# A change to a kernel

A Trainium2 kernel in Tile for eight cores. Each change is traced through the code before it is run; then its result is given, and at the end why.

## The inputs

From the reference program:

~~~python
kernel_name = 'mk_decoder_preln_d1_seqx_r4_df42ec'
~~~

The reference program's inputs, by name, type and shape, before any split over the cores:

~~~text
x: bfloat16 [32, 128, 256]
ctx_1024: bfloat16 [32, 128, 256]
L0_attn_Wq: bfloat16 [256, 256]
L0_attn_Wk: bfloat16 [256, 256]
L0_attn_Wv: bfloat16 [256, 256]
L0_attn_Wo: bfloat16 [256, 256]
L0_xattn_Wi_w: bfloat16 [8, 768]
L0_xattn_Wi_b: bfloat16 [8]
L0_xattn_Wf_w: bfloat16 [8, 768]
L0_xattn_Wf_b: bfloat16 [8]
L0_xattn_gn_w: bfloat16 [256]
L0_xattn_gn_b: bfloat16 [256]
L0_ffn_router_w: bfloat16 [256, 16]
L0_ffn_router_b: bfloat16 [16]
L0_ffn_w1: bfloat16 [16, 256, 512]
L0_ffn_b1: bfloat16 [16, 512]
L0_ffn_w2: bfloat16 [16, 512, 256]
L0_ffn_b2: bfloat16 [16, 256]
~~~

## The kernel

This version passes the check below. Parts that the changes do not touch are left out, as marked.

~~~python
import contextlib
import math
import concourse.bass as bass
import concourse.tile as tile
from concourse import mybir
BF = mybir.dt.bfloat16
F32 = mybir.dt.float32
ACT = mybir.ActivationFunctionType
OP = mybir.AluOpType
AX = mybir.AxisListType
NB = 4
D = 256
H = 8
HD = 32
E = 16
INNER = 512
TAU = HD ** 0.5
NEG = -1.0e30
CAP = 256
NS = 1024
NT = NS // 128
WARM = 640.0
YW = 2 * CAP + NS
def input_shard_spec():
    ax = ("core_a", "core_b", "hbm")
    return {"x": (ax, None, None), "ctx_1024": (ax, None, None)}
def kernel(tc, ins, outs):
# ... lines 28 to 35 left out
    ):
        front = contextlib.ExitStack()
        fp = front.enter_context(tc.sbuf_pool(name="front", bufs=1))
        fs = front.enter_context(tc.sbuf_pool(name="fwork", bufs=2))
# ... lines 40 to 42 left out
        def ptile(shape, dt, name, p=0):
            return banks[p].tile(shape, dt, tag="f", name=name)
        vcopy = nc.vector.tensor_copy
        acopy = nc.scalar.copy
        PR = range(2)
        BI = range(2)
        x_sb = fp.tile([128, NB, D], BF, name="x_sb")
        ctx_sb = fp.tile([128, NB, D], BF, name="ctx_sb")
        wrow = fp.tile([128, 4, 2, D], BF, name="wrow")
# ... lines 52 to 59 left out
        grow = fp.tile([8, 2, 768], BF, name="grow")
        nc.sync.dma_start(out=grow[:, 0, :], in_=ins["L0_xattn_Wi_w"][:, :])
        nc.sync.dma_start(out=grow[:, 1, :], in_=ins["L0_xattn_Wf_w"][:, :])
        brow8 = cp.tile([2, 8], BF, name="brow8")
# ... lines 64 to 66 left out
        gnw = fp.tile([128, D], BF, name="gnw")
        gnb = fp.tile([128, D], BF, name="gnb")
        nc.sync.dma_start(out=gnb[:], in_=ins["L0_xattn_gn_b"][:].partition_broadcast(128))
        nc.sync.dma_start(out=gnw[:], in_=ins["L0_xattn_gn_w"][:].partition_broadcast(128))
        rb = cp.tile([128, E], BF, name="rb")
        nc.sync.dma_start(out=rb[:], in_=ins["L0_ffn_router_b"][:].partition_broadcast(128))
        rw = cp.tile([128, 2, E], BF, name="rw")
        nc.sync.dma_start(out=rw[:], in_=ins["L0_ffn_router_w"][:].rearrange("(k p) e -> p k e", p=128))
        b1row = cp.tile([64, 128], BF, name="b1row")
        nc.sync.dma_start(out=b1row[:], in_=ins["L0_ffn_b1"][:].rearrange("e (m p) -> (e m) p", p=128))
        b2sb = cp.tile([128, D], BF, name="b2sb")
        w1 = wp.tile([128, E, 2, INNER], BF, name="w1")
        w2 = wp.tile([128, E, 4, D], BF, name="w2")
        PE_, ACT_, DVE_ = mybir.EngineType.PE, mybir.EngineType.Activation, mybir.EngineType.DVE
        warm = cp.tile([128, 512], BF, name="warm")
        nc.vector.memset(warm[:], 0.0)
        wps = wpool.tile([128, 512], F32, name="wps")
        def fill(n, after=None):
            with tc.high_priority(offset=-400):
                for _ in range(n):
                    mm = nc.tensor.matmul(wps[:], lhsT=warm[:, 0:128], rhs=warm[:], start=True, stop=True)
                    if after is not None:
                        tc.add_manual_dep(mm.ins, after.ins.name, mybir.DependencyInfo(mybir.DependencyClass.Sync, mybir.DependencyReason.DATA), reason="a late filler")
        fill(7)
        nc.scalar.preload_act_table_set("natural_log_exp_and_others")
        epsT = cp.tile([128, 1], F32, name="epsT")
        nc.vector.memset(epsT[:], 1e-5)
        lnT = cp.tile([128, 1], F32, name="lnT")
        nc.vector.memset(lnT[:], math.log(TAU))
        ones = fp.tile([64, 128], F32, name="ones")
        nc.vector.memset(ones[:], 1.0)
        gpad = fp.tile([128, 2, 2, 6, 64], BF, name="gpad")
        nc.vector.memset(gpad[:], 0.0)
        ctxM = [fp.tile([128, 2, 4, 2, 128], BF, name=f"ctxM{p}") for p in PR]
        nc.vector.memset(ctxM[0][:, 0], 0.0)
        ident = cp.tile([128, 128], BF, name="ident")
# ... lines 103 to 109 left out
        bmask = fp.tile([128, 2, 8, 16], BF, name="bmask")
# ... lines 111 to 113 left out
        cblk = fp.tile([128, 4, 32], BF, name="cblk")
# ... lines 115 to 118 left out
        iden3 = fp.tile([128, 2, 4, 8], BF, name="iden3")
        nc.gpsimd.memset(iden3[:], 0.0)
        nc.gpsimd.affine_select(out=iden3[:], in_=iden3[:], compare_op=OP.not_equal, fill=1.0, base=0, pattern=[[-32, 2], [-8, 4], [-1, 8]], channel_multiplier=1)
        brow = cp.tile([2, 8, 8], BF, name="brow")
        identf = fp.tile([64, 64], F32, name="identf")
        cmask = fp.tile([128, 128], BF, name="cmask")
        sel1 = fp.tile([128, 2, 8], BF, name="sel1")
        seln = fp.tile([128, 2, 8], BF, name="seln")
        gsp = [[fp.tile([128, 128], BF, name=f"{n}{p}") for n in "gm"] for p in PR]
        pm = fp.tile([64, 2], F32, name="pm")
        pmc = fp.tile([64, 4], F32, name="pmc")
        def const1():
            nc.gpsimd.tensor_copy(brow[:], brow8[:].unsqueeze(1).to_broadcast([2, 8, 8]))
            nc.gpsimd.tensor_tensor(out=sel1[:], in0=iden3[:, :, 0, :], in1=iden3[:, :, 1, :], op=OP.add)
            nc.gpsimd.tensor_tensor(out=sel1[:], in0=sel1[:], in1=iden3[:, :, 2, :], op=OP.add)
            nc.gpsimd.tensor_scalar(seln[:], sel1[:], -1.0, None, op0=OP.mult)
            nc.gpsimd.memset(cmask[:], 0.0)
            nc.gpsimd.affine_select(out=cmask[:], in_=cmask[:], compare_op=OP.is_ge, fill=NEG, base=0, pattern=[[1, 128]], channel_multiplier=-1)
            nc.gpsimd.tensor_copy(identf[:], ident[0:64, 0:64])
            for p in PR:
                for t in gsp[p]:
                    nc.gpsimd.memset(t[64:128], 0.0)
                nc.gpsimd.memset(vaug[p][:, :, :, HD:HD + 2], 1.0)
        def const2():
            nc.vector.tensor_reduce(out=pmc[:], in_=iden3[0:64].rearrange("p b c h -> p c b h"), axis=AX.XY, op=OP.add)
            nc.vector.tensor_scalar(pm[:, 0:1], pmc[:, 0:1], -1.0, None, op0=OP.add)
            nc.vector.tensor_scalar(pm[:, 1:2], pmc[:, 2:3], -1.0, None, op0=OP.mult)
        rt = {}
        def route_const():
            i1 = fp.tile([128, CAP], F32, name="i1")
# ... lines 149 to 166 left out
        def slot_const():
            nc.gpsimd.iota(rt["iotaS"][:], pattern=[[1, NS]], base=0, channel_multiplier=0, allow_small_or_imprecise_dtypes=True)
            nc.gpsimd.memset(S1[0][64:128], 0.0)
            nc.gpsimd.iota(S1[0][64:65], pattern=[[128, NT], [0, 128]], base=0, channel_multiplier=0, allow_small_or_imprecise_dtypes=True)
            nc.gpsimd.iota(S1[0][96:97], pattern=[[0, NT], [1, 128]], base=1, channel_multiplier=0, allow_small_or_imprecise_dtypes=True)
            nc.sync.dma_start(out=S1[1][64:128], in_=S1[0][64:128])
        lgx = [kp.tile([128, 2, E + 4], F32, name=f"lgx{p}") for p in PR]
        mkx = [kp.tile([128, 2, E], BF, name=f"mkx{p}") for p in PR]
        wx = [kp.tile([128, 2, E + 1], BF, name=f"wx{p}") for p in PR]
        gx = [kp.tile([128, 2, E + 1], BF, name=f"gx{p}") for p in PR]
        tg = [kp.tile([128, 2, 128], BF, name=f"tg{p}") for p in PR]
        wgt = [kp.tile([128, CAP], BF, name=f"wgt{p}") for p in PR]
        S1 = [kp.tile([128, NS], BF, name=f"S1{p}") for p in PR]
        offc = [kp.tile([64, 1], F32, name=f"offc{p}") for p in PR]
        cnt = [kp.tile([1, 3, E], mybir.dt.int32, name=f"cnt{p}") for p in PR]
        wf = [kp.tile([128, 2, E], F32, name=f"wf{p}") for p in PR]
        obf = kp.tile([128, NB, D], BF, name="obf")
        x2 = kp.tile([128, NB, D], F32, name="x2")
        hn = kp.tile([128, NB, D], BF, name="hn")
        rt["iotaS"] = cp.tile([64, NS], F32, name="iotaS")
        rt["iota1"] = cp.tile([128, CAP], BF, name="iota1")
        rt["onesB"] = cp.tile([128, 128], BF, name="onesB")
        rt["onesE"] = cp.tile([128, E], F32, name="onesE")
        rt["triS"] = cp.tile([128, 128], BF, name="triS")
        rt["rep16"] = cp.tile([64, E], F32, name="rep16")
        rt["nhalf"] = cp.tile([128, 16], F32, name="nhalf")
        rt["ebase"] = cp.tile([128, 2, E], F32, name="ebase")
        WT = fp.tile([128, 4, 2, D], BF, name="WT")
        vaug = [fp.tile([128, 2, H, HD + 2], BF, name=f"vaug{p}") for p in PR]
        ctxT = [fp.tile([128, 2, 2, 128], BF, name=f"ctxT{p}") for p in PR]
        gbias = cp.tile([64, 2], F32, name="gbias")
        b1T = cp.tile([128, 64], F32, name="b1T")
        def wtrans(i, eng):
            pt = ptile([128, 2, 2, 128], BF, "pt")
            for kd in range(2):
                for g in range(2):
                    nc.tensor.transpose(pt[:, kd, g], wrow[:, i, g, kd * 128:(kd + 1) * 128], ident[:])
            eng(WT[:, i].rearrange("p k d -> p (k d)"), pt[:].rearrange("p k g o -> p (k g o)"))
        def rstd(var, n, bias=None, scale=1.0, tag="ln"):
            ln = fs.tile([128, n], F32, tag=tag + "l", name="ln")
            nc.scalar.activation(ln[:], var, ACT.Ln, bias=(bias if bias is not None else 0.0), scale=scale)
            rs = fs.tile([128, n], F32, tag=tag + "r", name="rs")
            nc.scalar.activation(rs[:], ln[:], ACT.Exp, scale=-0.5)
            return rs
        def stats(src, mv, tag):
            st = fs.tile([128, 6], F32, tag="st" + tag, name="st", bufs=4)
            nc.vector.bn_stats(out=st[:], in_=src)
            nc.vector.bn_aggr(out=mv, in_=st[:])
        def transp(src, dst, eng, p):
            pt = ptile([128, 2, 2, 128], BF, "pt", p)
            for bi in BI:
                for k in range(2):
                    nc.tensor.transpose(pt[:, k, bi], src[:, bi, k * 128:(k + 1) * 128], ident[:])
            eng(dst, pt[:])
        def ctx_t(p):
            transp(ctx_sb[:, 2 * p:2 * p + 2], ctxT[p][:], acopy, p)
        def ctx_m(p):
            for q in range(4):
                nc.gpsimd.tensor_copy(ctxM[p][32 * q:32 * q + 32, :, q], ctxT[p][32 * q:32 * q + 32])
        def ctx_v(p):
            cv = ptile([128, 2, 2, 128], F32, "cv", p)
            for bi in BI:
                for k in range(2):
                    nc.tensor.matmul(cv[:, bi, k], lhsT=ctxT[p][:, k, bi], rhs=cblk[:].rearrange("p a c -> p (a c)"), start=(bi == 0 and k == 0), stop=(bi == 1 and k == 1))
            acopy(vaug[p][:, :, :, 0:HD], cv[:].rearrange("p b k (h d) -> p b (k h) d", d=HD))
        def gate_w():
            pt = ptile([128, 2, 6, 8], BF, "pt")
            for g in range(2):
                for c6 in range(6):
                    nc.tensor.transpose(pt[:, g, c6], grow[:, g, c6 * 128:(c6 + 1) * 128], ident[0:8, 0:8])
            gts8 = fs.tile([128, 2, 6, 8], BF, tag="gts8", name="gts8", bufs=1)
            acopy(gts8[:], pt[:])
            for g in range(2):
                for bi in BI:
                    (vcopy if bi else acopy)(gpad[:, g, bi, :, 32 * bi:32 * bi + 32].rearrange("p c (r h) -> p c r h", h=8), gts8[:, g].unsqueeze(2).to_broadcast([128, 6, 4, 8]))
            pt = ptile([128, 128], BF, "pt")
            nc.tensor.transpose(pt[:, 0:64], b1row[:], ident[0:64, 0:64])
            nc.tensor.transpose(pt[0:64, 64:66], brow[:].rearrange("o a h -> o (a h)"), ident[0:2, 0:2])
            acopy(b1T[:], pt[:, 0:64])
            acopy(gbias[:], pt[0:64, 64:66])
        st = [{} for _ in PR]
        def s_ln1(p):
            w = st[p]
            mv = fs.tile([128, 2, 2], F32, tag="mv1", name="mv1")
            for bi in BI:
                stats(x_sb[:, 2 * p + bi, :], mv[:, bi], "1")
            rs = rstd(mv[:, :, 1], 2, bias=epsT[:], tag="ln1")
            yield
            xn = fs.tile([128, 2, D], BF, tag="xn", name="xn")
            for bi in BI:
                nc.vector.tensor_scalar(xn[:, bi], x_sb[:, 2 * p + bi, :], mv[:, bi, 0:1], rs[:, bi:bi + 1], op0=OP.subtract, op1=OP.mult)
            yield
            w["xnT"] = fp.tile([128, 2, 2, 128], BF, name=f"xnT{p}")
            transp(xn, w["xnT"][:], vcopy, p)
            yield
        def s_qk(p):
            w = st[p]
            w["qks"] = fs.tile([128, 2, 2, D], BF, tag="qks", name="qks")
            for bi in BI:
                qk = ptile([128, 2, D], F32, "qk", p)
                for k in range(2):
                    nc.tensor.matmul(qk[:], lhsT=w["xnT"][:, k, bi], rhs=WT[:, 0:2, k, :], start=(k == 0), stop=(k == 1))
                (acopy if bi == 0 else vcopy)(w["qks"][:, bi], qk[:])
            yield
        def s_z(p):
            w = st[p]
            z = ptile([128, 2, 2, 128], F32, "z", p)
            nc.tensor.matmul(z[:], lhsT=ident[:], rhs=bmask[:].rearrange("p g a c -> p (g a c)").unsqueeze(1).to_broadcast([128, 2, 256]), start=True, stop=False)
            for bi in BI:
                for g in range(2):
                    nc.tensor.matmul(z[:, bi, g], lhsT=w["qks"][:, bi, 1, g * 128:(g + 1) * 128], rhs=w["qks"][:, bi, 0, g * 128:(g + 1) * 128], start=False, stop=(bi == 1 and g == 1))
            nm = fs.tile([128, 2, 2], F32, tag="nm", name="nm")
            nc.vector.tensor_reduce(out=nm[:], in_=z[:], axis=AX.X, op=OP.max)
            nms = fs.tile([128, 2, 2], F32, tag="nms", name="nms")
            nc.vector.tensor_scalar(nms[:], nm[:], -0.25, None, op0=OP.mult)
            yield
            w["P"] = fs.tile([128, 2, 2, 128], BF, tag="P", name="P")
            ssum = fs.tile([128, 2, 2], F32, tag="ssum", name="ssum")
            for bi in BI:
                for g in range(2):
                    nc.scalar.activation(w["P"][:, bi, g], z[:, bi, g], ACT.Exp, bias=nms[:, bi, g:g + 1], scale=0.25, accum_out=ssum[:, g, bi:bi + 1])
            vt = ptile([128, 2, 2, 128], F32, "vt", p)
            for g in range(2):
                for k in range(2):
                    nc.tensor.matmul(vt[:, g], lhsT=WT[:, 2, k, g * 128:(g + 1) * 128], rhs=w["xnT"][:, k], start=(g == 0 and k == 0), stop=(g == 1 and k == 1))
            yield
            rsum = fs.tile([128, 2, 2], F32, tag="rsum", name="rsum")
            nc.vector.reciprocal(rsum[:], ssum[:])
            w["vts"] = fs.tile([128, 2, 2, 128], BF, tag="vts", name="vts")
            nc.vector.tensor_tensor(out=w["vts"][:], in0=vt[:], in1=rsum[:].unsqueeze(3).to_broadcast([128, 2, 2, 128]), op=OP.mult)
            yield
        def s_ot(p):
            w = st[p]
            ot = ptile([128, 2, 2, 128], F32, "ot", p)
            for g in range(2):
                for bi in BI:
                    nc.tensor.matmul(ot[:, g, bi], lhsT=w["P"][:, bi, g], rhs=w["vts"][:, g, bi], start=(g == 0 and bi == 0), stop=(g == 1 and bi == 1))
            ots = fs.tile([128, 2, 2, 128], BF, tag="ots", name="ots")
            acopy(ots[:], ot[:])
            yield
            yy = ptile([128, 2, D], F32, "yy", p)
            for bi in BI:
                for g in range(2):
                    nc.tensor.matmul(yy[:, bi], lhsT=ots[:, g, bi], rhs=WT[:, 3, g, :], start=(bi == 0 and g == 0), stop=(bi == 1 and g == 1))
            bs = slice(2 * p, 2 * p + 2)
            w["x1"] = fp.tile([128, 2, D], F32, name=f"x1{p}")
            nc.vector.tensor_tensor(out=w["x1"][:], in0=yy[:], in1=x_sb[:, bs], op=OP.add)
            yield
        def s_ln2(p):
            w = st[p]
            mv = fs.tile([128, 2, 2], F32, tag="mv2", name="mv2")
            for bi in BI:
                stats(w["x1"][:, bi], mv[:, bi], "2")
            rs = rstd(mv[:, :, 1], 2, bias=epsT[:], tag="ln2")
            yield
            qn = fs.tile([128, 2, D], BF, tag="qn", name="qn")
            for bi in BI:
                i_ = nc.vector.tensor_scalar(qn[:, bi], w["x1"][:, bi], mv[:, bi, 0:1], rs[:, bi:bi + 1], op0=OP.subtract, op1=OP.mult)
                fill(2, i_)
            yield
            w["qnT"] = fp.tile([128, 2, 2, 128], BF, name=f"qnT{p}")
            transp(qn, w["qnT"][:], vcopy, p)
            nc.gpsimd.tensor_tensor(out=w["x1"][:], in0=w["x1"][:], in1=gnb[:].unsqueeze(1).to_broadcast([128, 2, D]), op=OP.add)
            yield
        def s_gi(p):
            w = st[p]
            w["gi"] = ptile([128, 2, 256], F32, "gi", p)
            for g in range(2):
                for bi in BI:
                    for c6 in range(2, 6):
                        nc.tensor.matmul(w["gi"][0:64, g, 0:128], lhsT=gpad[:, g, bi, c6, :], rhs=ctxT[p][:, c6 % 2, bi, :], start=(g == 0 and bi == 0 and c6 == 2), stop=False)
        def s_gates(p):
            w = st[p]
            gi = w["gi"]
            for g in (1, 0):
                for bi in BI:
                    for c6 in range(2):
                        nc.tensor.matmul(gi[0:64, g, 0:128], lhsT=gpad[:, g, bi, c6, :], rhs=w["qnT"][:, c6, bi], start=False, stop=(g == 0 and bi == 1 and c6 == 1))
            gif, gii = gi[0:64, 1, 0:128], gi[0:64, 0, 0:128]
            R = 64
            def t_(nme, dt=F32):
                return fs.tile([R, 128], dt, tag=nme, name=nme, bufs=1)
# ... lines 349 to 352 left out
            fm = t_("fm")
            nc.vector.tensor_scalar(fm[:], gif, gbias[:, 1:2], 0.0, op0=OP.add, op1=OP.min)
            yield
            ls = t_("ls")
            i_ = nc.vector.tensor_tensor(out=ls[:], in0=fm[:], in1=fa[:], op=OP.subtract)
            fill(3, i_)
            cs = t_("cs")
            i_ = nc.vector.tensor_tensor_scan(out=cs[:], data0=ones[:], data1=ls[:], initial=0.0, op0=OP.mult, op1=OP.add)
            fill(2, i_)
            ng = t_("ng")
            i_ = nc.vector.scalar_tensor_tensor(out=ng[:], in0=cs[:], scalar=gbias[:, 0:1], in1=gii, op0=OP.subtract, op1=OP.subtract)
            fill(2, i_)
            nmx = t_("nmx")
            i_ = nc.vector.tensor_tensor_scan(out=nmx[:], data0=ones[:], data1=ng[:], initial=3.0e38, op0=OP.mult, op1=OP.min)
            fill(3, i_)
            yield
            def split(src, nme, dst, eng):
                hi = t_(nme + "hi", BF)
                eng(hi[:], src[:])
                yield
                t = t_(nme + "t")
                nc.vector.scalar_tensor_tensor(out=t[:], in0=hi[:], scalar=pm[:, 0:1], in1=src[:], op0=OP.mult, op1=OP.add)
                u = t_(nme + "u", BF)
                eng(u[:], t[:])
                yield
                nc.vector.scalar_tensor_tensor(out=dst, in0=u[:], scalar=pm[:, 1:2], in1=t[:], op0=OP.mult, op1=OP.add)
            sg = split(ng, "g", gsp[p][0][0:64], acopy if p == 0 else nc.gpsimd.tensor_copy)
            sm_ = split(nmx, "m", gsp[p][1][0:64], vcopy)
            for _ in range(2):
                next(sg)
                next(sm_)
            dd = t_("dd")
            (nc.vector if p == 0 else nc.gpsimd).tensor_tensor(out=dd[:], in0=nmx[:], in1=cs[:], op=OP.subtract)
            for g in (sm_, sg):
                for _ in g:
                    pass
            yield
            dtp = ptile([128, R], F32, "dtp", p)
            nc.tensor.transpose(dtp[:], dd[:], identf[:])
            w["emT"] = fs.tile([128, 2, 8], F32, tag="em", name="em")
            nc.scalar.activation(w["emT"][:], dtp[:].rearrange("p (b c h) -> p b c h", b=2, c=4)[:, :, 0, :], ACT.Exp, bias=lnT[:])
            yield
        def s_xa(p):
            w = st[p]
            gs, ms = gsp[p]
            work = [(bi, hh) for bi in BI for hh in range(2)]
            eps, cts, num = {}, {}, {}
            w["numS"] = fp.tile([128, 2, H, HD + 2], F32, name=f"numS{p}")
            def ep_mm(bi, hh):
                ep = ptile([128, 4, 128], F32, "ep", p)
                nc.tensor.matmul(ep[:], lhsT=ident[:], rhs=cmask[:].unsqueeze(1).to_broadcast([128, 4, 128]), start=True, stop=False)
                nc.tensor.matmul(ep[:], lhsT=gs[:], rhs=seln[:, bi, hh * 4:hh * 4 + 4].unsqueeze(2).to_broadcast([128, 4, 128]), start=False, stop=False)
                for q in range(4):
                    nc.tensor.matmul(ep[:, q], lhsT=sel1[:, bi, hh * 4 + q:hh * 4 + q + 1].to_broadcast([128, 128]), rhs=ms[:], start=False, stop=(q == 3))
                dm = fs.tile([128, 4, 128], BF, tag="dm", name="dm", bufs=3)
                nc.scalar.activation(dm[:], ep[:], ACT.Exp)
                w["dm"] = dm
                eps[(bi, hh)] = dm
            def st_mm(bi, hh):
                s_ = ptile([128, 4, 128], F32, "stp", p)
                for q in range(4):
                    nc.tensor.matmul(s_[:, q], lhsT=ctxM[p][:, hh, q, bi, :], rhs=w["qnT"][:, hh, bi], start=True, stop=True)
                ct = fs.tile([128, 4, 128], BF, tag="ct", name="ct", bufs=3)
                nc.vector.tensor_tensor(out=ct[:], in0=s_[:], in1=eps.pop((bi, hh))[:], op=OP.mult)
                cts[(bi, hh)] = ct
            def num_mm(bi, hh):
                if hh == 0:
                    numt = ptile([128, 2, 256], F32, "num", p)
                    num[bi] = numt[:].rearrange("p a b -> p (a b)")[:, 0:H * (HD + 2)].rearrange("p (h d) -> p h d", h=H)
                ct = cts.pop((bi, hh))
                for q in range(4):
                    nc.tensor.matmul(num[bi][:, hh * 4 + q], lhsT=ct[:, q], rhs=vaug[p][:, bi, hh * 4 + q, :], start=True, stop=True)
                if hh == 1:
                    acopy(w["numS"][:, bi], num.pop(bi))
            for i in range(len(work) + 2):
                if i < len(work):
                    ep_mm(*work[i])
                if 1 <= i <= len(work):
                    st_mm(*work[i - 1])
                if i >= 2:
                    num_mm(*work[i - 2])
                yield
        def s_norm(p):
            w = st[p]
            late = p == 1
            bs = slice(2 * p, 2 * p + 2)
            num, dn = w["numS"][:, :, :, 0:HD], w["numS"][:, :, :, HD]
            sq = fs.tile([128, 2, H, HD], F32, tag="sq", name="sq", bufs=1)
            nc.scalar.activation(sq[:], num, ACT.Square)
            den = fs.tile([128, 2, H], F32, tag="den", name="den")
            nc.vector.scalar_tensor_tensor(out=den[:], in0=dn, scalar=-1.0, in1=w["emT"][:], op0=OP.mult, op1=OP.max)
            nc.vector.tensor_tensor(out=den[:], in0=dn, in1=den[:], op=OP.max)
            nc.vector.tensor_scalar(den[:], den[:], TAU * 1e-6, (HD * 1e-5) ** 0.5, op0=OP.add, op1=OP.mult)
            n2 = fs.tile([128, 2, H], F32, tag="n2", name="n2")
            nc.vector.tensor_tensor(out=n2[:], in0=den[:], in1=den[:], op=OP.mult)
            yield
            var = fs.tile([128, 2, H], F32, tag="var", name="var")
            i_ = nc.vector.tensor_reduce(out=var[:], in_=sq[:], axis=AX.X, op=OP.add)
            fill(3 if not late else 0, i_)
            v2 = fs.tile([128, 2 * H], F32, tag="v2", name="v2")
            nc.vector.tensor_tensor(out=v2[:], in0=var[:].rearrange("p a h -> p (a h)"), in1=n2[:].rearrange("p a h -> p (a h)"), op=OP.add)
            if late:
                rs = fs.tile([128, 2 * H], F32, tag="gnr", name="rsg")
                nc.gpsimd.tensor_scalar(v2[:], v2[:], 1.0 / HD, None, op0=OP.mult)
                nc.gpsimd.tensor_tensor(out=rs[:], in0=v2[:], in1=rt["nhalf"][:], op=OP.pow)
            else:
                rs = rstd(v2[:], 2 * H, scale=1.0 / HD, tag="gn")
            yield
            t1 = fs.tile([128, 2, D], BF, tag="t1", name="t1", bufs=1)
            i_ = nc.vector.tensor_tensor(out=t1[:].rearrange("p a (h d) -> p a h d", h=H), in0=num, in1=rs[:].rearrange("p (a h) -> p a h", a=2).unsqueeze(3).to_broadcast([128, 2, H, HD]), op=OP.mult)
            fill(3 if not late else 0, i_)
            t2 = fs.tile([128, 2, D], BF, tag="t2", name="t2", bufs=1)
            i_ = nc.vector.tensor_tensor(out=t2[:], in0=t1[:], in1=gnw[:].unsqueeze(1).to_broadcast([128, 2, D]), op=OP.mult)
            fill(3 if not late else 0, i_)
            nc.gpsimd.tensor_tensor(out=x2[:, 2 * p + 1], in0=t2[:, 1], in1=w["x1"][:, 1], op=OP.add)
            nc.vector.tensor_tensor(out=x2[:, 2 * p], in0=t2[:, 0], in1=w["x1"][:, 0], op=OP.add)
            mv = fs.tile([128, 2, 2], F32, tag="mv3", name="mv3")
            stats(x2[:, 2 * p], mv[:, 0], "3")
            yield
            stats(x2[:, 2 * p + 1], mv[:, 1], "3")
            if late:
                a = fs.tile([128, 2], F32, tag="ln3l", name="a3")
                nc.gpsimd.tensor_scalar(a[:], mv[:, :, 1], 1e-5, None, op0=OP.add)
                rs = fs.tile([128, 2], F32, tag="ln3r", name="r3")
                nc.gpsimd.tensor_tensor(out=rs[:], in0=a[:], in1=rt["nhalf"][:, 0:2], op=OP.pow)
            else:
                rs = rstd(mv[:, :, 1], 2, bias=epsT[:], tag="ln3")
            yield
            for bi in BI:
                nc.vector.tensor_scalar(hn[:, 2 * p + bi], x2[:, 2 * p + bi], mv[:, bi, 0:1], rs[:, bi:bi + 1], op0=OP.subtract, op1=OP.mult)
            yield
            hnT = fs.tile([128, 2, 2, 128], BF, tag="hnT", name="hnT")
            transp(hn[:, bs], hnT[:], vcopy, p)
            yield
            rl = ptile([128, 2, E], F32, "rl", p)
            for bi in BI:
                for k in range(2):
                    nc.tensor.matmul(rl[:, bi], lhsT=hnT[:, k, bi], rhs=rw[:, k], start=(bi == 0 and k == 0), stop=(bi == 1 and k == 1))
            yield
            lg = lgx[p][:, :, 0:E]
            nc.vector.tensor_tensor(out=lg, in0=rl[:], in1=rb[:].unsqueeze(1).to_broadcast([128, 2, E]), op=OP.add)
            t8 = fs.tile([128, 2, 8], F32, tag="t8", name="t8")
            for bi in BI:
                nc.vector.max(out=t8[:, bi], in_=lgx[p][:, bi, 0:E])
            ee = fs.tile([128, 2, E], F32, tag="ee", name="ee")
            w["ee"] = ee
            nc.vector.tensor_tensor(out=ee[:], in0=lg, in1=t8[:, :, 0:1].to_broadcast([128, 2, E]), op=OP.subtract)
            if late:
                nc.gpsimd.tensor_tensor(out=ee[:], in0=rt["ebase"][:], in1=ee[:], op=OP.pow)
            else:
                nc.scalar.activation(ee[:], ee[:], ACT.Exp)
            nc.vector.memset(t8[:, :, 4:8], -3.0e38)
            lr = fs.tile([128, 2, E + 4], F32, tag="lr", name="lr")
            for bi in BI:
                nc.vector.match_replace(out=lr[:, bi], in_to_replace=t8[:, bi], in_values=lgx[p][:, bi], imm_value=3.0e38)
            mk = mkx[p][:]
            i_ = nc.vector.tensor_tensor(out=mk, in0=lg, in1=lr[:, :, 0:E], op=OP.not_equal)
            fill(3 if not late else 0, i_)
            yield
            rk = ptile([128, 3, E], F32, "rk", p)
            nc.tensor.matmul(rk[:, 2], lhsT=rt["onesB"][:], rhs=mkx[p][:, 0], start=True, stop=False)
            nc.tensor.matmul(rk[:, 2], lhsT=rt["onesB"][:], rhs=mkx[p][:, 1], start=False, stop=False)
            nc.tensor.matmul(rk[:, 0], lhsT=rt["triS"][:], rhs=mkx[p][:, 0], start=False, stop=False)
            nc.tensor.matmul(rk[:, 1], lhsT=rt["triS"][:], rhs=mkx[p][:, 1], start=False, stop=False)
            nc.tensor.matmul(rk[:, 1], lhsT=rt["onesB"][:], rhs=mkx[p][:, 0], start=False, stop=True)
            yield
            cb = rk[:, 2]
            nc.vector.tensor_scalar(cnt[p][:, 0], cb[0:1], 1.0, None, op0=OP.max)
            wc = fs.tile([1, E], F32, tag="wc", name="wc")
            nc.vector.tensor_scalar(wc[:], cb[0:1], -20.0, WARM, op0=OP.mult, op1=OP.add)
            nc.vector.tensor_scalar(cnt[p][:, 2], wc[:], 512.0, 1.0, op0=OP.min, op1=OP.max)
            i_ = nc.vector.scalar_tensor_tensor(out=wf[p][:], in0=rk[:, 0:2], scalar=1.0, in1=mk, op0=OP.add, op1=OP.mult)
            fill(3 if not late else 0, i_)
            off = fs.tile([128, E], F32, tag="off", name="off")
            nc.vector.tensor_tensor_scan(out=off[:], data0=rt["onesE"][:], data1=cb, initial=0.0, op0=OP.mult, op1=OP.add)
            i_ = nc.vector.tensor_tensor(out=off[:], in0=off[:], in1=cb, op=OP.subtract)
            fill(3 if not late else 0, i_)
            nc.vector.tensor_scalar(cnt[p][:, 1], off[0:1], float(CAP), None, op0=OP.add)
            oj = fs.tile([64, E], F32, tag="oj", name="oj")
            nc.vector.tensor_tensor(out=oj[:], in0=off[0:64], in1=rt["rep16"][:], op=OP.mult)
            nc.vector.tensor_reduce(out=offc[p][:], in_=oj[:], axis=AX.X, op=OP.add)
            for bi in BI:
                nc.vector.tensor_scalar(tg[p][:, bi, 49:64], cb[:, 0:E - 1], 2.0, None, op0=OP.mult)
            (nc.gpsimd if late else nc.vector).tensor_scalar(S1[p][0:64], rt["iotaS"][0:64], offc[p][:], None, op0=OP.is_ge)
            (nc.gpsimd if late else nc.vector).tensor_scalar(wx[p][:, :, 1:E + 1], wf[p][:], 2.0, None, op0=OP.mult)
            yield
            cc = fs.tile([128, 2, E], F32, tag="cc", name="cc")
            nc.vector.tensor_tensor(out=cc[:], in0=mk, in1=ee[:], op=OP.mult)
            cs4 = fs.tile([128, 2], F32, tag="cs4", name="cs4")
            nc.vector.tensor_reduce(out=cs4[:], in_=cc[:], axis=AX.X, op=OP.add)
            rc = fs.tile([128, 2], F32, tag="rc", name="rc")
            nc.vector.reciprocal(rc[:], cs4[:])
            nc.vector.tensor_tensor(out=gx[p][:, :, 1:E + 1], in0=cc[:], in1=rc[:].unsqueeze(2).to_broadcast([128, 2, E]), op=OP.mult)
            gd = fs.tile([128, 2, E], F32, tag="gd", name="gd")
            nc.vector.tensor_tensor(out=gd[:], in0=gx[p][:, :, 1:E + 1], in1=gx[p][:, :, 0:E], op=OP.subtract)
            nc.vector.tensor_copy(tg[p][:, :, 16:32], gd[:])
            nc.vector.tensor_tensor(out=tg[p][:, :, 32:48], in0=gd[:], in1=tg[p][:, :, 16:32], op=OP.subtract)
            (nc.gpsimd if late else nc.vector).tensor_tensor(out=tg[p][:, :, 0:E], in0=wx[p][:, :, 1:E + 1], in1=wx[p][:, :, 0:E], op=OP.subtract)
            nc.gpsimd.tensor_copy(tg[p][:, :, 80:96], gx[p][:, :, 1:E + 1])
            yield
        def pair(p):
            yield from s_ln1(p)
            yield from s_qk(p)
            yield from s_z(p)
            if p == 0:
                gate_w()
            s_gi(p)
            yield from s_ot(p)
            yield from s_ln2(p)
            yield from s_gates(p)
            yield from s_xa(p)
            if p == 0:
                yield from s_norm(p)
        side = {i: [] for i in range(64)}
        side[0] += [lambda: wtrans(0, vcopy), lambda: wtrans(1, acopy), lambda: fill(3), lambda: nc.vector.memset(ctxM[0][:, 1], 0.0)]
        side[1] += [const1]
        side[2] += [lambda: wtrans(2, acopy)]
        side[3] += [lambda: ctx_t(0), lambda: wtrans(3, acopy), const2]
        side[4] += [lambda: ctx_v(0)]
        side[5] += [lambda: ctx_m(0)]
        side[7] += [lambda: nc.gpsimd.memset(ctxM[1][:], 0.0), lambda: ctx_t(1)]
        side[9] += [lambda: ctx_v(1), lambda: ctx_m(1)]
        side[13] += [route_const]
        side[16] += [slot_const]
        A, B = pair(0), pair(1)
        for i, _ in enumerate(A):
            for f in side[i]:
                f()
        for _ in B:
            pass
        fps.close()
        mps = contextlib.ExitStack()
        pf = mps.enter_context(tc.psum_pool(name="pf", bufs=5))
        pn = mps.enter_context(tc.psum_pool(name="pn", bufs=2))
        pa = mps.enter_context(tc.psum_pool(name="pa", bufs=1))
        banks[0] = banks[1] = pf
        Lm = {}
        LT = [sp.tile([128, NT, CAP], BF, name="LT0", bufs=1), None]
        ysT = [sp.tile([128, 2, YW], BF, name="ysT0", bufs=1), None]
        every = [None, None]
        accp = {}
        def build_L(h, e):
            L = sp.tile([128, 2, CAP], BF, tag="L", name="L", bufs=6)
            for t in range(2):
                nc.vector.tensor_scalar(L[:, t], rt["iota1"][:], wf[h][:, t, e:e + 1], None, op0=OP.is_equal)
            Lm[(h, e)] = L
        def prep_T(h):
            tp = ptile([128, 2, 128], BF, "tp")
            for t in range(2):
                nc.tensor.transpose(tp[:, t], tg[h][:, t], ident[:])
            yield
            vcopy(wgt[h][:], tp[:].rearrange("p t c -> p (t c)"))
        def acc_start(h):
            accp[h] = pa.tile([128, 2, D], F32, tag="a", name="accp")
            for t in range(2):
                nc.tensor.matmul(accp[h][:, t], lhsT=wgt[h][:, t * 128:(t + 1) * 128], rhs=b2sb[:], start=(t == 0), stop=False)
        def build_LT(h, s2):
            V = ptile([128, 2, CAP], F32, "V")
            for k in range(2):
                s = 2 * s2 + k
                nc.tensor.matmul(V[:, k], lhsT=S1[h][:, s * 128:(s + 1) * 128], rhs=wgt[h][:], start=(k == 0), stop=(k == 1))
            r = sp.tile([128, 2, CAP], BF, tag="r", name="r", bufs=2)
            nc.scalar.activation(r[:], V[:], ACT.Relu)
            yield
            nc.vector.scalar_tensor_tensor(out=LT[h][:, 2 * s2:2 * s2 + 2], in0=r[:], scalar=1.5, in1=r[:], op0=OP.is_le, op1=OP.mult)
        one = {e: nc.engines[e].to_reg(1) for e in (PE_, ACT_, DVE_)}
        step = {e: [nc.engines[e].to_reg(v) for v in (2, CAP, YW)] for e in (ACT_, DVE_)}
        regs = {}
        def load_regs(h):
            _, n_pe = nc.values_load_multi_w_load_instructions(cnt[h][0:1, 0, :], engines=[PE_], min_val=1, max_val=CAP, skip_runtime_bounds_check_because="counts of a half's 256 tokens, clamped to at least 1")
            _, n_act = nc.values_load_multi_w_load_instructions(cnt[h][0:1, 0, :], engines=[ACT_], min_val=1, max_val=CAP, skip_runtime_bounds_check_because="counts of a half's 256 tokens, clamped to at least 1")
            _, n_dve = nc.values_load_multi_w_load_instructions(cnt[h][0:1, 0, :], engines=[DVE_], min_val=1, max_val=CAP, skip_runtime_bounds_check_because="counts of a half's 256 tokens, clamped to at least 1")
            _, o_y = nc.values_load_multi_w_load_instructions(cnt[h][0:1, 1, :], engines=[ACT_ if h == 0 else DVE_], min_val=CAP, max_val=CAP + NS, skip_runtime_bounds_check_because="prefix sums of the counts")
            _, f_pe = nc.values_load_multi_w_load_instructions(cnt[h][0:1, 2, :], engines=[PE_], min_val=1, max_val=512, skip_runtime_bounds_check_because="clamped to 1..512")
            regs[h] = (n_pe, n_act, n_dve, o_y, f_pe)
# ... lines 628 to 631 left out
        def stage_a(h, e):
            n_pe, n_act, n_dve, o_y, f_pe = regs[h]
            o = one[PE_]
            q = 2 * (e % 4)
            nc.tensor.move_shape([psh[q], psh[q + 1]], [[(o, n_pe[e]), (o, o), (o, o), (o, o)], [(o, f_pe[e]), (o, o), (o, o), (o, o)]])
            sm, sf = psh[q], psh[q + 1]
            xg = ptile([128, 2, CAP], F32, "xg")
            nc.tensor.matmul(xg[:].rearrange("p a c -> p (a c)").shape_from_register(sf), lhsT=ident[:], rhs=w1[:, e, 0, :].shape_from_register(sf), start=True, stop=True)
            for dc in range(2):
                for t in range(2):
                    b = 2 * h + t
                    nc.tensor.matmul(xg[:, dc].shape_from_register(sm), lhsT=hn[:, b, dc * 128:(dc + 1) * 128], rhs=Lm[(h, e)][:, t].shape_from_register(sm), start=(t == 0), stop=(t == 1))
            ye = ACT_ if h == 0 else DVE_
            q = 4 * (e % 4)
            for en, sh, n in ((DVE_, dsh, n_dve), (ACT_, ash, n_act)):
                o = one[en]
                c2, ccap, cyw = step[en]
                col = [(o, n[e]), (o, o), (o, o), (o, o)]
                pair = [(o, n[e]), (ccap, c2), (o, o), (o, o)]
                y = [[(o, n[e]), (0, c2), (ccap, c2), (o, o)], [(o, n[e]), (o_y[e], c2), (cyw, c2), (o, o)]] if en == ye else []
                own = [col] if en == ACT_ else [pair]
                nc.engines[en].move_shape(sh[q:q + 1 + len(y)], own + y)
            xgs = sp.tile([128, 2, CAP], BF, tag="xgs", name="xgs", bufs=3)
            fl = lambda t: t[:].rearrange("p a c -> p (a c)")
            nc.vector.tensor_copy(fl(xgs).shape_from_register(dsh[q]), fl(xg).shape_from_register(dsh[q]))
            ysh = (ash if h == 0 else dsh)[q + 1:q + 3]
            return dict(h=h, e=e, xgs=xgs, An=ash[q], ysh=ysh, sm=sm)
        def stage_b(w):
            h, e, sm = w["h"], w["e"], w["sm"]
            hm = sp.tile([128, 4, CAP], BF, tag="hm", name="hm", bufs=3)
            for m2 in range(2):
                hp = pn.tile([128, 2, CAP], F32, tag="n", name="hp")
# ... lines 664 to 671 left out
        def stage_c(w):
            h, e, sm, hm = w["h"], w["e"], w["sm"], w["hm"]
            yT = ptile([128, 2, CAP], F32, "yT")
            for dc in range(2):
                for m in range(4):
                    nc.tensor.matmul(yT[:, dc].shape_from_register(sm), lhsT=w2[:, e, m, dc * 128:(dc + 1) * 128], rhs=hm[:, m].shape_from_register(sm), start=(m == 0), stop=(m == 3))
            yo = ysT[h][:].rearrange("p a c -> p (a c)").shape_from_register(w["ysh"][1])
            yi = yT[:].rearrange("p a c -> p (a c)").unsqueeze(1).to_broadcast([128, YW // CAP, 2 * CAP]).shape_from_register(w["ysh"][0])
            if h == 0:
                nc.scalar.activation(yo, yi, ACT.Copy)
            else:
                nc.vector.tensor_copy(yo, yi)
        def comb(h, s):
            tr = ptile([128, 2, 128], BF, "tr")
            for dc in range(2):
                nc.tensor.transpose(tr[:, dc], ysT[h][:, dc, CAP + s * 128:CAP + (s + 1) * 128], ident[:])
            yg = sp.tile([128, D], BF, tag="yg", name="yg", bufs=4)
            (acopy if h == 1 and s % 2 else vcopy)(yg[:], tr[:].rearrange("p a c -> p (a c)"))
            yield
            for t in range(2):
                nc.tensor.matmul(accp[h][:, t], lhsT=LT[h][:, s, t * 128:(t + 1) * 128], rhs=yg[:], start=False, stop=(s == NT - 1 and t == 1))
        def fin(h, t):
            nc.vector.tensor_tensor(out=obf[:, 2 * h + t], in0=accp[h][:, t], in1=x2[:, 2 * h + t], op=OP.add)
        def send(h):
            mine = obf[:, 2 * h:2 * h + 2].rearrange("p b d -> p (b d)")
            with tc.collective(replica_groups=[list(range(8))], shared_outs=[every[h][:]], sems=1) as cc:
                (recv,) = cc.sems
                cc.remote_dma_broadcast_einops(every[h][:], mine, remote_sem=recv, repeat="R p f -> S p R f")
                cc.wait_inc(recv, 16, acquire=[every[h][:]])
            for t in range(2):
                nc.sync.dma_start(out=out[:].rearrange("(r b) s d -> s r b d", r=8)[:, :, 2 * h + t], in_=every[h][:, :, t * D:(t + 1) * D])
        with tc.manual_schedule(engines={PE_, ACT_, DVE_}):
            g0 = sp.tile([128, 1], BF, name="g0", bufs=1)
            nc.scalar.activation(g0[:], st[1]["dm"][:, 0, 0:1], ACT.Gelu, bias=st[0]["ee"][:, 0, 0:1])
            for e in range(3):
                build_L(0, e)
            load_regs(0)
            seq = [(h, e) for h in range(2) for e in range(E)]
            later = {i: [] for i in range(64)}
            later[0].append(lambda: prep_T(0))
            later[15].append(lambda: prep_T(1))
            for s in range(NT // 2):
                later[2 + s].append(lambda s=s: build_LT(0, s))
                later[17 + 3 * s].append(lambda s=s: build_LT(1, s))
            for s in range(NT):
                later[18 + s].append(lambda s=s: comb(0, s))
            nb = s_norm(1)
            ws, open_ = {}, []
            for i in range(len(seq) + 2):
                if i + 3 < len(seq):
                    build_L(*seq[i + 3])
                if i == 17:
                    acc_start(0)
                if i in (27, 28):
                    fin(0, i - 27)
                if i < len(seq):
                    ws[i] = stage_a(*seq[i])
                if 0 <= i <= 11:
                    next(nb, None)
                if i == 11:
                    load_regs(1)
                if i == 13:
                    for _ in nb:
                        pass
                    front.close()
                    back = contextlib.ExitStack()
                    lp = back.enter_context(tc.sbuf_pool(name="late", bufs=1))
                    LT[1] = lp.tile([128, NT, CAP], BF, name="LT1")
                    ysT[1] = lp.tile([128, 2, YW], BF, name="ysT1")
                    every = [lp.tile([128, 8, 2 * D], BF, name=f"every{h}") for h in range(2)]
                for g in open_:
                    for _ in g:
                        pass
                open_ = [f() for f in later[i]]
                for g in open_:
                    next(g)
                if 0 <= i - 1 < len(seq):
                    stage_b(ws[i - 1])
                if 0 <= i - 2 < len(seq):
                    stage_c(ws.pop(i - 2))
            acc_start(1)
            gs_ = []
            for s in range(NT + 2):
                if s < NT:
                    gs_.append(comb(1, s))
                    next(gs_[-1])
                if s >= 2:
                    next(gs_[s - 2], None)
            for t in range(2):
                fin(1, t)
# ... lines 762 to 766 left out
~~~

## The check

Each version is built for the chip and then run in the instruction-level simulator with its race detector on. The run must end, and the outputs must be finite and agree with the reference within bounds. A version can fail by a data race, a semaphore race, a deadlock, NaN or inf, wrong values, a read of memory that it has not written, or a refusal by the build. The simulator fills memory that was never written with NaN and refuses most reads of bytes that still belong to an earlier tile. Tile gives a tile its slot at its first write; tiles of one tag take their slots in the order in which the code first writes them, while other ready work may be reordered; a deadlock over slots is found when the kernel is built.

## Change 1, to the kernel above

~~~diff
--- before.py
+++ after.py
@@ -305,27 +305,28 @@
             acopy(ots[:], ot[:])
             yield
             yy = ptile([128, 2, D], F32, "yy", p)
+            nc.tensor.matmul(yy[:], lhsT=ident[:], rhs=x_sb[:, 2 * p:2 * p + 2], start=True, stop=False)
             for bi in BI:
                 for g in range(2):
-                    nc.tensor.matmul(yy[:, bi], lhsT=ots[:, g, bi], rhs=WT[:, 3, g, :], start=(bi == 0 and g == 0), stop=(bi == 1 and g == 1))
-            bs = slice(2 * p, 2 * p + 2)
-            w["x1"] = fp.tile([128, 2, D], F32, name=f"x1{p}")
-            nc.vector.tensor_tensor(out=w["x1"][:], in0=yy[:], in1=x_sb[:, bs], op=OP.add)
+                    nc.tensor.matmul(yy[:, bi], lhsT=ots[:, g, bi], rhs=WT[:, 3, g, :], start=False, stop=(bi == 1 and g == 1))
+            w["yy"] = yy
             yield
         def s_ln2(p):
             w = st[p]
             mv = fs.tile([128, 2, 2], F32, tag="mv2", name="mv2")
             for bi in BI:
-                stats(w["x1"][:, bi], mv[:, bi], "2")
+                stats(w["yy"][:, bi], mv[:, bi], "2")
             rs = rstd(mv[:, :, 1], 2, bias=epsT[:], tag="ln2")
             yield
             qn = fs.tile([128, 2, D], BF, tag="qn", name="qn")
             for bi in BI:
-                i_ = nc.vector.tensor_scalar(qn[:, bi], w["x1"][:, bi], mv[:, bi, 0:1], rs[:, bi:bi + 1], op0=OP.subtract, op1=OP.mult)
+                i_ = nc.vector.tensor_scalar(qn[:, bi], w["yy"][:, bi], mv[:, bi, 0:1], rs[:, bi:bi + 1], op0=OP.subtract, op1=OP.mult)
                 fill(2, i_)
             yield
             w["qnT"] = fp.tile([128, 2, 2, 128], BF, name=f"qnT{p}")
             transp(qn, w["qnT"][:], vcopy, p)
+            w["x1"] = fp.tile([128, 2, D], F32, name=f"x1{p}")
+            acopy(w["x1"][:], w.pop("yy")[:])
             nc.gpsimd.tensor_tensor(out=w["x1"][:], in0=w["x1"][:], in1=gnb[:].unsqueeze(1).to_broadcast([128, 2, D]), op=OP.add)
             yield
         def s_gi(p):
@@ -506,8 +507,7 @@
             for bi in BI:
                 nc.vector.match_replace(out=lr[:, bi], in_to_replace=t8[:, bi], in_values=lgx[p][:, bi], imm_value=3.0e38)
             mk = mkx[p][:]
-            i_ = nc.vector.tensor_tensor(out=mk, in0=lg, in1=lr[:, :, 0:E], op=OP.not_equal)
-            fill(3 if not late else 0, i_)
+            nc.vector.tensor_tensor(out=mk, in0=lg, in1=lr[:, :, 0:E], op=OP.not_equal)
             yield
             rk = ptile([128, 3, E], F32, "rk", p)
             nc.tensor.matmul(rk[:, 2], lhsT=rt["onesB"][:], rhs=mkx[p][:, 0], start=True, stop=False)
@@ -517,24 +517,24 @@
             nc.tensor.matmul(rk[:, 1], lhsT=rt["onesB"][:], rhs=mkx[p][:, 0], start=False, stop=True)
             yield
             cb = rk[:, 2]
+            nc.vector.scalar_tensor_tensor(out=wf[p][:], in0=rk[:, 0:2], scalar=1.0, in1=mk, op0=OP.add, op1=OP.mult)
             nc.vector.tensor_scalar(cnt[p][:, 0], cb[0:1], 1.0, None, op0=OP.max)
+            off = fs.tile([128, E], F32, tag="off", name="off")
+            nc.vector.tensor_tensor_scan(out=off[:], data0=rt["onesE"][:], data1=cb, initial=0.0, op0=OP.mult, op1=OP.add)
             wc = fs.tile([1, E], F32, tag="wc", name="wc")
             nc.vector.tensor_scalar(wc[:], cb[0:1], -20.0, WARM, op0=OP.mult, op1=OP.add)
+            nc.vector.tensor_tensor(out=off[:], in0=off[:], in1=cb, op=OP.subtract)
             nc.vector.tensor_scalar(cnt[p][:, 2], wc[:], 512.0, 1.0, op0=OP.min, op1=OP.max)
-            i_ = nc.vector.scalar_tensor_tensor(out=wf[p][:], in0=rk[:, 0:2], scalar=1.0, in1=mk, op0=OP.add, op1=OP.mult)
-            fill(3 if not late else 0, i_)
-            off = fs.tile([128, E], F32, tag="off", name="off")
-            nc.vector.tensor_tensor_scan(out=off[:], data0=rt["onesE"][:], data1=cb, initial=0.0, op0=OP.mult, op1=OP.add)
-            i_ = nc.vector.tensor_tensor(out=off[:], in0=off[:], in1=cb, op=OP.subtract)
-            fill(3 if not late else 0, i_)
             nc.vector.tensor_scalar(cnt[p][:, 1], off[0:1], float(CAP), None, op0=OP.add)
+            for bi in BI:
+                nc.vector.tensor_scalar(tg[p][:, bi, 49:64], cb[:, 0:E - 1], 2.0, None, op0=OP.mult)
+            yield
             oj = fs.tile([64, E], F32, tag="oj", name="oj")
             nc.vector.tensor_tensor(out=oj[:], in0=off[0:64], in1=rt["rep16"][:], op=OP.mult)
             nc.vector.tensor_reduce(out=offc[p][:], in_=oj[:], axis=AX.X, op=OP.add)
-            for bi in BI:
-                nc.vector.tensor_scalar(tg[p][:, bi, 49:64], cb[:, 0:E - 1], 2.0, None, op0=OP.mult)
-            (nc.gpsimd if late else nc.vector).tensor_scalar(S1[p][0:64], rt["iotaS"][0:64], offc[p][:], None, op0=OP.is_ge)
-            (nc.gpsimd if late else nc.vector).tensor_scalar(wx[p][:, :, 1:E + 1], wf[p][:], 2.0, None, op0=OP.mult)
+            nc.gpsimd.tensor_scalar(S1[p][0:64], rt["iotaS"][:], offc[p][:], None, op0=OP.is_ge)
+            nc.vector.tensor_scalar(wx[p][:, :, 1:E + 1], wf[p][:], 2.0, None, op0=OP.mult)
+            nc.vector.tensor_tensor(out=tg[p][:, :, 0:E], in0=wx[p][:, :, 1:E + 1], in1=wx[p][:, :, 0:E], op=OP.subtract)
             yield
             cc = fs.tile([128, 2, E], F32, tag="cc", name="cc")
             nc.vector.tensor_tensor(out=cc[:], in0=mk, in1=ee[:], op=OP.mult)
@@ -547,7 +547,6 @@
             nc.vector.tensor_tensor(out=gd[:], in0=gx[p][:, :, 1:E + 1], in1=gx[p][:, :, 0:E], op=OP.subtract)
             nc.vector.tensor_copy(tg[p][:, :, 16:32], gd[:])
             nc.vector.tensor_tensor(out=tg[p][:, :, 32:48], in0=gd[:], in1=tg[p][:, :, 16:32], op=OP.subtract)
-            (nc.gpsimd if late else nc.vector).tensor_tensor(out=tg[p][:, :, 0:E], in0=wx[p][:, :, 1:E + 1], in1=wx[p][:, :, 0:E], op=OP.subtract)
             nc.gpsimd.tensor_copy(tg[p][:, :, 80:96], gx[p][:, :, 1:E + 1])
             yield
         def pair(p):
@@ -578,6 +577,8 @@
         for i, _ in enumerate(A):
             for f in side[i]:
                 f()
+            if i == 31:
+                break
         for _ in B:
             pass
         fps.close()
@@ -706,13 +707,15 @@
             for e in range(3):
                 build_L(0, e)
             load_regs(0)
+            for _ in A:
+                pass
             seq = [(h, e) for h in range(2) for e in range(E)]
             later = {i: [] for i in range(64)}
             later[0].append(lambda: prep_T(0))
-            later[15].append(lambda: prep_T(1))
+            later[17].append(lambda: prep_T(1))
             for s in range(NT // 2):
-                later[2 + s].append(lambda s=s: build_LT(0, s))
-                later[17 + 3 * s].append(lambda s=s: build_LT(1, s))
+                later[3 + s].append(lambda s=s: build_LT(0, s))
+                later[19 + 3 * s].append(lambda s=s: build_LT(1, s))
             for s in range(NT):
                 later[18 + s].append(lambda s=s: comb(0, s))
             nb = s_norm(1)
@@ -726,11 +729,11 @@
                     fin(0, i - 27)
                 if i < len(seq):
                     ws[i] = stage_a(*seq[i])
-                if 0 <= i <= 11:
-                    next(nb, None)
-                if i == 11:
+                if i in (0, 1, 5, 6, 8, 9, 10, 11, 12, 13, 14):
+                    next(nb)
+                if i == 13:
                     load_regs(1)
-                if i == 13:
+                if i == 16:
                     for _ in nb:
                         pass
                     front.close()
~~~

### Trace

1. The diff, in order.
 - `s_ot`: an identity matmul now adds `x_sb` into PSUM tile `yy`. `x1` is no longer made there, and `w["yy"]` lives on.
 - `s_ln2`: the statistics and `qn` read `yy`. `x1` is written by `acopy` after the transposes.
 - `s_norm`: the `mk` filler goes. The block after `rk` is reordered, gains a yield after the `tg` columns 49:64, and loses two fillers. `S1` goes to gpsimd for both halves; `wx` and `tg[..., 0:E]` go to vector and move up.
 - The front loop breaks at `i == 31`. The rest of `A` is drained inside the manual schedule, after `load_regs(0)`.
 - `later`: `prep_T(1)` moves to 17, `build_LT(0, s)` to 3+s and `build_LT(1, s)` to 19+3s.
 - `nb` is advanced at i in (0, 1, 5, 6, 8, 9, 10, 11, 12, 13, 14). `load_regs(1)` is at 13; the drain and `front.close()` are at 16.

2. Identity matmul. `lhsT=ident` is 128x128 BF, and the moving operand `x_sb[:, 2p:2p+2]` is BF with 512 columns, so it fills one 2 KiB bank in F32. It carries `start=True` and covers all 512 columns. The four later matmuls carry `start=False` and add into 256-column halves. The PSUM page of the Trainium skill says that a first matmul clears the bits of the whole bank and sets those it writes, so later ones add. `x_sb` is BF, so the identity product returns its values. The sum is the old `yy + x`.

3. Does a longer-lived `yy` block the "f" slots? `gi` is also held from `s_gi` to `s_gates`, and `transp` then asks for `pt`. The readers of `yy` are the two `bn_stats`, the two `tensor_scalar` and the `acopy`. None of them reads `pt`, so `yy` can be released whether or not `pt` has a slot, and `gi` waits only for `qnT`, which needs one further slot. The pool's buffer count is in lines left out. With two slots `pt` simply waits for the `acopy`. No cycle follows.

4. Engines for the moved reads. VectorE and ScalarE read PSUM. The gpsimd add of `gnb` still works on `x1` in SBUF. `x1` is written by `acopy` before that add and before its use in `s_norm`. In `scalar_tensor_tensor(out=wf...)`, only `rk` is in PSUM and `mk` is in SBUF. `S1`, `iotaS` and `offc` are SBUF tiles, so gpsimd may touch them.

5. Where does `i == 31` stop `A`? The printed yields are: `s_ln1` 3 (i 0–2), `s_qk` 1 (3), `s_z` 3 (4–6), `s_ot` 2 (7–8), `s_ln2` 3 (9–11), `s_gates` 4 (12–15) and `s_xa` 6 (16–21). Yield k of `s_norm` then comes at i = 21 + k, so 31 is k = 10. Listing them: after `n2` 1, `rs` 2, first `x2` stats 3, second stats 4, `hn` 5, `hnT` 6, `rl` 7, `mk` 8, `rk` 9, and the new yield 10. Four lines of `s_gates` are left out and could hold a yield; as printed the break falls on the new yield.

6. At k = 10, everything that reads `rk` is traced: `wf`, `cnt` rows 0, 1 and 2, `off`, and the `tg` 49:64 columns. The remainder (`oj`, `offc`, `S1`, `wx`, `gx`, `tg`) reads SBUF only and calls no `fill`, so `fps.close()` cuts off nothing it needs. The name `A` keeps the generator alive after the break. The largest `side` key used is 16, so no side work is lost.

7. Half 0 in the manual block. `g0` reads `st[0]["ee"]`, made in segment 8. `build_L(0, 0..2)` reads `wf[0]` and `load_regs(0)` reads `cnt[0]`, both made in segment 10. `prep_T(0)` at i=0 reads `tg[0]`, finished by the drain of `A` just above. `wgt[0]` is written when `open_` is drained at i=1, and `build_LT(0, 0)` starts at i=3. This half is consistent.

8. Half 1, late part. `prep_T(1)` at 17 follows the full drain of `nb` at 16. `wgt[1]` is copied at 18 and `build_LT(1, 0)` starts at 19. `LT[1]` is created at 16 and first written at 20. The last build starts at 28 and ends at 29, before `acc_start(1)`. Front tiles are closed only after `nb` has ended.

9. Half 1, early part: is `wf[1]` written before `build_L(1, 0)` reads it? Calls to `next(nb)`: i=0 segment 1, i=1 segment 2, i=5 segment 3, i=6 segment 4, i=8 segment 5, i=9 segment 6, i=10 segment 7, i=11 segment 8, i=12 segment 9 (ends at the `rk` matmuls), i=13 segment 10, i=14 segment 11. Segment 10 begins with `scalar_tensor_tensor(out=wf[p][:], ...)`, so the first write of `wf[1]` is traced during i=13.

10. The order inside an iteration is `build_L(*seq[i + 3])`, then `fin`, then `stage_a`, then `next(nb)`. At i=13, `seq[16]` is (1, 0). Hence `build_L(1, 0)` issues `tensor_scalar(L[:, t], rt["iota1"][:], wf[h][:, t, e:e + 1], ...)` with h=1 before the write of step 9. At i=12 the index is `seq[15]`, which is (0, 15) and harmless; at i=14 it is (1, 1), after the write. Exactly one expert's two reads come too early.

11. Does anything close it? Previously `next(nb)` ran at every i from 0 to 11, so segment 10 ran at i=9, four iterations ahead. Dependencies follow traced order, so the read at 13 gets no wait on the later write; the write is instead ordered behind the read. Vector is under the manual schedule, which also keeps it in this order. The only printed writer of `wf[1]` is `s_norm(1)`. `route_const` is partly left out, and no printed line suggests that it fills `wf`.

12. `load_regs(1)` at i=13 comes after `next(nb)`, so `cnt[1]` is written first, and `stage_a(1, 0)` at i=16 has its registers.

13. Weighing: the PSUM residual, the early break and the half 0 order hold. The read of `wf[1]` at i=13 precedes its first write in the traced order on every schedule, so it touches a tile with no contents, before any wrong sum could reach an output. The forecast is a failure by a read of never-written memory; wrong values would come next if that read went unreported.

Verdict before the run: it reads memory that it has not written, or goes out of bounds (chance of passing: 4 in 100).

### Result

The version read memory that it had not written, or went out of bounds.

~~~text
concourse.bass_interp.WorkerFailure: Worker process crashed during simulation: 1 (exit code 1), 2 (exit code 1), 3 (exit code 1), 4 (exit code 1), 5 (exit code 1), 6 (exit code 1), 7 (exit code 1), 8 (exit code 1)
Worker 1 raised RuntimeError: Attempt to read data for sbuf tensor wf1_246 (id: 60) accessed memory that's uninitialized
(The other workers' errors are in this exception's `raised`, and on stderr.)
~~~

## Trying a fix

Steps 9 and 10 found it: `wf1_246` is `wf[1]`, read by `build_L(1, 0)` at i=13 before segment 10 of `s_norm(1)` writes it. With `build_L` ahead of `next(nb)` inside an iteration, segment 10 must come by i=12; shifting the advances keeps the build's lead of three iterations.

~~~diff
--- before.py
+++ after.py
@@ -730,5 +730,5 @@
                 if i < len(seq):
                     ws[i] = stage_a(*seq[i])
-                if i in (0, 1, 5, 6, 8, 9, 10, 11, 12, 13, 14):
+                if i in (0, 1, 4, 5, 7, 8, 9, 10, 11, 12, 13):
                     next(nb)
                 if i == 13:
~~~

Ten advances now fall at i=12 or earlier, so `wf[1]` and `cnt[1]` are written before `build_L(1, 0)` and `load_regs(1)` at i=13. Each of `rl` and `rk` still stays open for one iteration, after the last `V` of half 0 at i=6, so the five "f" slots should suffice. The remaining risk is a fault that the crash hid, in the drained tail of `A`, the longer-held `yy` or the later front close. A pass is likelier than not. Chance of passing: 84 in 100.

The patched version passed the check.

The run confirms that the order fault is cured and that the shifted `nb` schedule builds and gives right values in the simulator; the patched version was not run on a chip. No semaphore or extra wait is written in. What it gives up is part of the change's spacing: segments 3 to 11 each run one iteration earlier than the change placed them. The `yy` and drain hunks were run only together, so the pass does not test either one alone.

## Why change 1 failed

The deciding rule comes from the code and from Tile's tracking: dependencies follow traced order, so a read gets no wait on a write traced after it. Before the change, segment 10 of `s_norm(1)` ran at i=9, four iterations ahead of the read, so the write was traced first and the read was ordered after it.

A chip would be harmed as well (not run): expert 0 of half 1 would compare `iota1` against whatever bytes the slot held, giving a wrong selection matrix.

The trace in hindsight. The forecast was right, and steps 9 and 10 decided it; both hold. One clause of step 1 is false: only the `tg[..., 0:E]` line moves up, while `wx` keeps its place after `S1`, now behind the new yield; nothing later rests on it. The failure settles step 11's doubt about a writer in the omitted part of `route_const`. Step 5 leaned on omitted lines of `s_gates`, and step 3 on an unseen buffer count; the patched version keeps those lines and passed, so neither the break nor the slots failed there.

To carry over. When a change delays a generator's segments inside a software-pipelined loop, recount in which iteration each tile's first write is traced, and compare it with lookahead reads such as `seq[i + 3]`, including their order within that one iteration.
